# Second-pass store and refill schedule of the x_sb slots on the SP queue, regrouped from per-image alternation into bursts

A Trainium2 kernel in raw Bass, reviewed for correctness before it was run.

## The reference

~~~python
import numpy as np
import jax
import jax.numpy as jnp
def _softmax(x, axis=-1):
    return jax.nn.softmax(x, axis=axis)
def _gelu(x):
    return jax.nn.gelu(x, approximate=True)
def _silu(x):
    return jax.nn.silu(x)
def _sigmoid(x):
    return jax.nn.sigmoid(x)
def _layernorm(x, axis=-1, eps=1e-5):
    m = jnp.mean(x, axis=axis, keepdims=True)
    v = jnp.var(x, axis=axis, keepdims=True)
    return (x - m) / jnp.sqrt(v + eps)
def _scatter_add(tgt, idx, src, axis=0):
    return tgt.at[idx].add(src)
def _segment_sum(src, seg, n):
    return jax.ops.segment_sum(src, seg, n)
kernel_name = 'mk_conv_seq_d1_conv_nchw32_8a6eb4'
def setup_inputs(seed: int = 0):
    np.random.seed(seed)
    _w = jnp.asarray
    def _rec_inputs():
        import jax
        import jax.numpy as jnp
        _gk = jax.random.key(seed)
        x = -7.109e-05 + 0.9999 * jax.random.normal(jax.random.fold_in(_gk, 1), (8, 32, 512, 512), jnp.float32)
        return x
    x = _rec_inputs()
    def _L0_conv_setup():
        import jax, jax.numpy as jnp
        import numpy as np
        from jax import lax
        _H = np.array([0.11154074335008017, 0.4946238903983854, 0.7511339080215775, 0.3152503517092432, -0.22626469396516913, -0.12976686756709563, 0.09750160558707936, 0.02752286553001629, -0.031582039318031156, 0.0005538422009938016, 0.004777257511010651, -0.00107730108499558])
        _L = 12
        _RLO = _H
        _RHI = _H[::-1].copy()
        _RHI[1::2] *= -1.0
        _ANA = np.stack([_RLO, _RHI])
        _SYN = np.stack([_RLO[::-1], _RHI[::-1]])
        _LEVEL = 4
        def _afb1d(x, axis):
            x = jnp.moveaxis(x, axis, -1)
            N = x.shape[-1]
            out = (N + _L - 1) // 2
            p = 2 * (out - 1) - N + _L
            pad = [(0, 0)] * (x.ndim - 1) + [(p // 2, (p + 1) // 2)]
            xp = jnp.pad(x, pad, mode='symmetric')
            lead = xp.shape[:-1]
            xf = xp.reshape(-1, 1, xp.shape[-1])
            k = jnp.asarray(_ANA, x.dtype)[:, None, :]
            y = lax.conv_general_dilated(xf, k, (2,), 'VALID', dimension_numbers=('NCH', 'OIH', 'NCH'))
            y = y.reshape(*lead, 2, out)
            lo = jnp.moveaxis(y[..., 0, :], -1, axis)
            hi = jnp.moveaxis(y[..., 1, :], -1, axis)
            return (lo, hi)
        def _sfb1d(lo, hi, axis):
            lo = jnp.moveaxis(lo, axis, -1)
            hi = jnp.moveaxis(hi, axis, -1)
            lead = lo.shape[:-1]
            N = lo.shape[-1]
            xf = jnp.stack([lo.reshape(-1, N), hi.reshape(-1, N)], axis=1)
            k = jnp.asarray(_SYN, lo.dtype)[None, :, :]
            y = lax.conv_general_dilated(xf, k, (1,), [(1, 1)], lhs_dilation=(2,), dimension_numbers=('NCH', 'OIH', 'NCH'))
            y = y[:, 0].reshape(*lead, 2 * N + 2 - _L)
            return jnp.moveaxis(y, -1, axis)
        def _dwt2(x, J):
            ll, yh = (x, [])
            for _ in range(J):
                lo, hi = _afb1d(ll, -1)
                ll, lh = _afb1d(lo, -2)
                hl, hh = _afb1d(hi, -2)
                yh.append(jnp.stack([lh, hl, hh], axis=2))
            return (ll, yh)
        def _idwt2(yl, yh):
            ll = yl
            for h in yh[::-1]:
                if ll.shape[-2] > h.shape[-2]:
                    ll = ll[..., :-1, :]
                if ll.shape[-1] > h.shape[-1]:
                    ll = ll[..., :-1]
                lo = _sfb1d(ll, h[:, :, 0], -2)
                hi = _sfb1d(h[:, :, 1], h[:, :, 2], -2)
                ll = _sfb1d(lo, hi, -1)
            return ll
        key = jax.random.key(seed)
        k0, k1, k2 = jax.random.split(key, 3)
        B, CIN, COUT, HW = (8, 32, 32, 512)
        HC = 42
        scale = 1.0 / (CIN * COUT)
        x = jax.random.normal(k0, (B, CIN, HW, HW), dtype=jnp.float32)
        w_yl = scale * jax.random.uniform(k1, (CIN, COUT, HC, HC), dtype=jnp.float32)
        w_yh = scale * jax.random.uniform(k2, (CIN, COUT, 3, HC, HC), dtype=jnp.float32)
        return {'x': x, 'w_yl': w_yl, 'w_yh': w_yh}
    _L0_conv_all = _L0_conv_setup()
    _L0_conv_in = {k: v for k, v in _L0_conv_all.items() if k in ('w_yl', 'w_yh', )}
    del _L0_conv_all
    return {
        "x": x,
        "L0_conv_w_yl": _L0_conv_in["w_yl"],
        "L0_conv_w_yh": _L0_conv_in["w_yh"],
    }
def reference(x, L0_conv_w_yl, L0_conv_w_yh):
    import jax
    import jax.numpy as jnp
    def _L0_conv_ref(x, w_yl, w_yh):
        import jax, jax.numpy as jnp
        import numpy as np
        from jax import lax
        _H = np.array([0.11154074335008017, 0.4946238903983854, 0.7511339080215775, 0.3152503517092432, -0.22626469396516913, -0.12976686756709563, 0.09750160558707936, 0.02752286553001629, -0.031582039318031156, 0.0005538422009938016, 0.004777257511010651, -0.00107730108499558])
        _L = 12
        _RLO = _H
        _RHI = _H[::-1].copy()
        _RHI[1::2] *= -1.0
        _ANA = np.stack([_RLO, _RHI])
        _SYN = np.stack([_RLO[::-1], _RHI[::-1]])
        _LEVEL = 4
        def _afb1d(x, axis):
            x = jnp.moveaxis(x, axis, -1)
            N = x.shape[-1]
            out = (N + _L - 1) // 2
            p = 2 * (out - 1) - N + _L
            pad = [(0, 0)] * (x.ndim - 1) + [(p // 2, (p + 1) // 2)]
            xp = jnp.pad(x, pad, mode='symmetric')
            lead = xp.shape[:-1]
            xf = xp.reshape(-1, 1, xp.shape[-1])
            k = jnp.asarray(_ANA, x.dtype)[:, None, :]
            y = lax.conv_general_dilated(xf, k, (2,), 'VALID', dimension_numbers=('NCH', 'OIH', 'NCH'))
            y = y.reshape(*lead, 2, out)
            lo = jnp.moveaxis(y[..., 0, :], -1, axis)
            hi = jnp.moveaxis(y[..., 1, :], -1, axis)
            return (lo, hi)
        def _sfb1d(lo, hi, axis):
            lo = jnp.moveaxis(lo, axis, -1)
            hi = jnp.moveaxis(hi, axis, -1)
            lead = lo.shape[:-1]
            N = lo.shape[-1]
            xf = jnp.stack([lo.reshape(-1, N), hi.reshape(-1, N)], axis=1)
            k = jnp.asarray(_SYN, lo.dtype)[None, :, :]
            y = lax.conv_general_dilated(xf, k, (1,), [(1, 1)], lhs_dilation=(2,), dimension_numbers=('NCH', 'OIH', 'NCH'))
            y = y[:, 0].reshape(*lead, 2 * N + 2 - _L)
            return jnp.moveaxis(y, -1, axis)
        def _dwt2(x, J):
            ll, yh = (x, [])
            for _ in range(J):
                lo, hi = _afb1d(ll, -1)
                ll, lh = _afb1d(lo, -2)
                hl, hh = _afb1d(hi, -2)
                yh.append(jnp.stack([lh, hl, hh], axis=2))
            return (ll, yh)
        def _idwt2(yl, yh):
            ll = yl
            for h in yh[::-1]:
                if ll.shape[-2] > h.shape[-2]:
                    ll = ll[..., :-1, :]
                if ll.shape[-1] > h.shape[-1]:
                    ll = ll[..., :-1]
                lo = _sfb1d(ll, h[:, :, 0], -2)
                hi = _sfb1d(h[:, :, 1], h[:, :, 2], -2)
                ll = _sfb1d(lo, hi, -1)
            return ll
        yl, yh = _dwt2(x, _LEVEL)
        yl_out = jnp.einsum('bixy,ioxy->boxy', yl, w_yl)
        yh_out = yh[:-1] + [jnp.einsum('bicxy,iocxy->bocxy', yh[-1], w_yh)]
        return _idwt2(yl_out, yh_out)
    def _gn(v, G=16, eps=1e-5):
        B_, C_, H_, W_ = v.shape
        g = v.reshape(B_, G, C_ // G, H_, W_)
        m = jnp.mean(g, axis=(2, 3, 4), keepdims=True)
        s = jnp.var(g, axis=(2, 3, 4), keepdims=True)
        return ((g - m) / jnp.sqrt(s + eps)).reshape(v.shape)
    def _ln_c(v, eps=1e-6):
        m = jnp.mean(v, axis=1, keepdims=True)
        s = jnp.var(v, axis=1, keepdims=True)
        return (v - m) / jnp.sqrt(s + eps)
    def _ln_t(v, eps=1e-5):
        m = jnp.mean(v, axis=-1, keepdims=True)
        s = jnp.var(v, axis=-1, keepdims=True)
        return (v - m) / jnp.sqrt(s + eps)
    def _to_tokens(v):
        B_, C_, H_, W_ = v.shape
        return v.reshape(B_, C_, H_ * W_).transpose(0, 2, 1)
    def _from_tokens(t, like):
        B_, C_, H_, W_ = like.shape
        return t.transpose(0, 2, 1).reshape(B_, C_, H_, W_)
    x = _L0_conv_ref(x, L0_conv_w_yl, L0_conv_w_yh)
    return x
_drawn_inputs = setup_inputs
def setup_inputs(seed=0):
    import zlib
    import numpy as np
    out = dict(_drawn_inputs(seed))
    spreads = {}
    factors = {'L0_conv_w_yl': 200.0, 'L0_conv_w_yh': 200.0}
    for name, (base, spread) in spreads.items():
        noise = np.random.default_rng([zlib.crc32(name.encode()), seed]).standard_normal(out[name].shape)
        drawn = base * np.exp(spread * noise) if base else spread * noise
        out[name] = jnp.asarray(drawn.astype(out[name].dtype))
    for name, factor in factors.items():
        out[name] = (out[name] * factor).astype(out[name].dtype)
    return out
~~~

## The kernel before

This version passed the check below.

~~~python
from contextlib import ExitStack
import numpy as np
import concourse.bass as bass
from concourse import mybir
from concourse.alu_op_type import AluOpType as ALU
F32 = mybir.dt.float32
P = 128
BATCH, CHANNELS, SIZE = 8, 32, 512
IMAGES = BATCH * CHANNELS
ROW_RUN = SIZE // P
SEGS = SIZE // P
BANDS, COEFS = 2, 42
ROWS = BANDS * COEFS
NEAR, STEP3, TILE = 25, 16, 32
SLOTS = 8
TURNS = IMAGES // SLOTS
TURNS_BATCH = CHANNELS // SLOTS
GROUP = 4
HALVES = SLOTS // GROUP
Q = 4
LINES = ROWS // Q
STEPS = -(-LINES // 4)
FULL = LINES // 4
U = 14
PARTS = ROWS // U
WBUFS = 3
QB = Q * BATCH
W_CHUNK = U * 4 * CHANNELS
EARLY = 6
LO = np.array([0.11154074335008017, 0.4946238903983854, 0.7511339080215775, 0.3152503517092432,
               -0.22626469396516913, -0.12976686756709563, 0.09750160558707936, 0.02752286553001629,
               -0.031582039318031156, 0.0005538422009938016, 0.004777257511010651, -0.00107730108499558])
TAPS = len(LO)
HI = LO[::-1] * np.where(np.arange(TAPS) % 2, -1.0, 1.0)
LEVELS = 4
def analysis(n, taps):
    out = (n + TAPS - 1) // 2
    pad = (2 * (out - 1) - n + TAPS) // 2
    m = np.zeros((out, n))
    for r in range(out):
        for k in range(TAPS):
            c = 2 * r + k - pad
            c = -1 - c if c < 0 else c
            c = 2 * n - 1 - c if c >= n else c
            m[r, c] += taps[k]
    return m
def synthesis(n, taps):
    m = np.zeros((2 * n + 2 - TAPS, n))
    for s in range(m.shape[0]):
        for r in range(n):
            k = s + TAPS - 2 - 2 * r
            if 0 <= k < TAPS:
                m[s, r] = taps[k]
    return m
def low(levels):
    a, s, sizes = np.eye(SIZE), np.eye(SIZE), [SIZE]
    for _ in range(levels):
        a = analysis(sizes[-1], LO) @ a
        s = s @ synthesis(a.shape[0], LO)[:sizes[-1]]
        sizes.append(a.shape[0])
    return a, s, sizes[-1]
A3H, A4, A3W = 0, 128, 464
SW, SH, EYE, NEG = 592, 1104, 1616, 1744
CONSTS = NEG + 32
def constants():
    a, s, n = low(LEVELS - 1)
    last = np.concatenate([analysis(n, t) for t in (LO, HI)])
    back = np.concatenate([s @ synthesis(COEFS, t)[:n] for t in (LO, HI)], axis=1)
    c = np.zeros((P, CONSTS))
    for g in range(SEGS):
        part = slice(TILE * g, TILE * g + TILE)
        near = slice(STEP3 * g, STEP3 * g + NEAR)
        for r in range(ROW_RUN):
            at = A3H + TILE * r
            c[part, at:at + NEAR] = a[near, P * g + r:P * g + P:ROW_RUN].T
        for m in range(GROUP):
            turned = TILE * ((g + m) % SEGS)
            c[turned:turned + NEAR, A4 + ROWS * m:A4 + ROWS * (m + 1)] = last[:, near].T
        at = A3W + TILE * g
        c[:, at:at + NEAR] = a[near, P * g:P * g + P].T
    c[:ROWS, SW:SW + SIZE] = back.T
    for r in range(ROW_RUN):
        c[:ROWS, SH + P * r:SH + P * r + P] = back[r::ROW_RUN].T
    c[:, EYE:EYE + P] = np.eye(P)
    c[:, NEG:NEG + 32] = -np.tile(np.eye(32), (4, 1))
    return c.astype(np.float32)
def lines(v):
    return 4 if v < FULL else LINES - 4 * FULL
def wavelet_mix_kernel(nc, x, w_full, w_rest, consts, out):
    x_rows = x.rearrange("b i (p r) w -> (b i) p r w", r=ROW_RUN)
    out_rows = out.rearrange("b i (p r) w -> (b i) p r w", r=ROW_RUN)
    with ExitStack() as ctx:
        def sb(name, shape):
            return ctx.enter_context(nc.sbuf_tensor(name, shape, F32))
        def sem(name):
            return ctx.enter_context(nc.semaphore(name))
        def sems(name, n):
            return [sem(f"{name}{i}") for i in range(n)]
        const = sb("const", [P, CONSTS])
        x_sb = sb("x_sb", [P, SLOTS, ROW_RUN, SIZE])
        mix_sb = sb("mix_sb", [P, STEPS, BATCH, 4, ROWS])
        pick = sb("pick", [P, 2, ROWS])
        spread = sb("spread", [P, 2, SIZE])
        IMAGE = ROW_RUN * SIZE
        work = sb("work", [P, EARLY * IMAGE])
        along_h = work[:, 0:GROUP * SIZE].rearrange("p (m w) -> p m w", m=GROUP)
        at = GROUP * SIZE
        turned = work[:, at:at + SEGS * GROUP * ROWS].rearrange("p (k m r) -> p k m r", k=SEGS, m=GROUP)
        at += SEGS * GROUP * ROWS
        third = work[:, at:at + GROUP * ROWS]
        at += GROUP * ROWS
        coef = work[:, at:at + CHANNELS * ROWS].rearrange("p (r i) -> p r i", i=CHANNELS)
        used = at + CHANNELS * ROWS
        free = (EARLY * IMAGE - used) // IMAGE
        early = work[:, :].rearrange("p (a r w) -> p a r w", a=EARLY, r=ROW_RUN)
        early = [early[:, (e - free) % EARLY] for e in range(EARLY)]
        both = sb("both", [P, WBUFS * W_CHUNK + 2 * 4 * U * QB])
        w_sb = both[:, 0:WBUFS * W_CHUNK].rearrange("p (a n) -> p a n", a=WBUFS)
        at = WBUFS * W_CHUNK
        diag = both[:, at:at + 2 * 4 * U * QB].rearrange(
            "p (a l u n) -> p a l u n", a=2, l=4, u=U)
        delta = both[:, 0:2 * CHANNELS * ROWS].rearrange("p (a r) -> p a r", r=ROWS)
        assert 2 * CHANNELS * ROWS <= at
        stage = both[:, at:at + STEPS * Q * ROWS].rearrange("p (v r) -> p v r", v=STEPS)
        ps = ctx.enter_context(nc.psum_tensor("ps", [P, 8, 512], F32))
        const_loaded = sem("const_loaded")
        cleared = sem("cleared")
        diag_cleared = sem("diag_cleared")
        x_loaded = sems("x_loaded", SLOTS)
        h_done = sems("h_done", HALVES)
        h_begun = sem("h_begun")
        h_copied = sem("h_copied")
        t_done = sem("t_done")
        t_copied = sem("t_copied")
        w_done = sem("w_done")
        w_copied = sem("w_copied")
        c_done = sem("c_done")
        c_copied = sem("c_copied")
        m_done = sem("m_done")
        m_copied = sem("m_copied")
        w_loaded = sems("w_loaded", WBUFS)
        low_built = sems("low_built", 2)
        high_built = sems("high_built", 2)
        mixed = sems("mixed", 2)
        mixed_copied = sems("mixed_copied", 2)
        first_staged = sem("first_staged")
        staged = sem("staged")
        d_done = sem("d_done")
        d_copied = sem("d_copied")
        picked = sems("picked", 2)
        s_done = sems("s_done", 2)
        s_copied = sems("s_copied", 2)
        o_done = sems("o_done", 2)
        added = sems("added", 2)
        x_stored = sems("x_stored", SLOTS)
        early_loaded = sems("early_loaded", EARLY)
        early_stored = sem("early_stored")
        block = ctx.enter_context(nc.Block())
        @block.gpsimd
        def _(pool):
            nc.gpsimd.memset(mix_sb[:, FULL], 0.0).then_inc(cleared, 1)
            nc.gpsimd.memset(pick[:], 0.0).then_inc(cleared, 1)
            nc.gpsimd.memset(spread[:], 0.0).then_inc(cleared, 1)
        @block.sync
        def _(sp):
            sp.dma_start(const[:], consts).then_inc(const_loaded, 16)
            for c in range(SLOTS):
                sp.dma_start(x_sb[:, c], x_rows[c]).then_inc(x_loaded[c], 16)
            with sp.Fori(1, TURNS) as t:
                for c in range(SLOTS):
                    if c % GROUP == 0:
                        sp.wait_ge(h_done[c // GROUP], t)
                    sp.dma_start(x_sb[:, c], x_rows[SLOTS * t + c]).then_inc(x_loaded[c], 16)
            def load_w(c, v, weights):
                sp.dma_start(w_sb[:, c % WBUFS, 0:weights.shape[-1]], weights).then_inc(w_loaded[c % WBUFS], 16)
            def weights_used(c, v):
                sp.wait_ge(mixed[c % 2], PARTS // 2 * v + c // 2 + 2)
            def load_early(e):
                sp.dma_start(early[e], x_rows[IMAGES - 2 * SLOTS + e]).then_inc(early_loaded[e], 16)
            for c in range(WBUFS):
                load_w(c, 0, w_full[c])
            for e in range(free):
                load_early(e)
            for c in range(WBUFS, PARTS):
                weights_used(c - WBUFS, 0)
                load_w(c, 0, w_full[c])
                sp.wait_ge(m_done, STEPS * BATCH)
                load_early(free + c - WBUFS)
            with sp.Fori(1, FULL) as v:
                for c in range(PARTS):
                    if c < WBUFS:
                        weights_used(c + PARTS - WBUFS, v - 1)
                    else:
                        weights_used(c - WBUFS, v)
                    load_w(c, v, w_full[PARTS * v + c])
            for e in range(free + WBUFS, EARLY):
                load_early(e)
            for c in range(PARTS):
                if c < WBUFS:
                    weights_used(c + PARTS - WBUFS, FULL - 1)
                else:
                    weights_used(c - WBUFS, FULL)
                load_w(c, FULL, w_rest[c])
            def store(c, t, first):
                sp.wait_ge(added[1], SLOTS * t + c + 2)
                sp.dma_start(out_rows[first + c], x_sb[:, c]).then_inc(x_stored[c], 16)
            def refill(c, t, first):
                sp.wait_ge(x_stored[c], 16 * (t - (c < EARLY)))
                sp.dma_start(x_sb[:, c], x_rows[first + c]).then_inc(x_loaded[c], 16)
            for c in range(SLOTS):
                store(c, 0, IMAGES - SLOTS)
                if 2 <= c < 2 + EARLY:
                    refill(c - 2, 2, IMAGES - 3 * SLOTS)
                elif c >= 2:
                    refill(c - 2, 1, IMAGES - 2 * SLOTS)
            for c in range(SLOTS):
                if c < EARLY:
                    sp.wait_ge(added[1], SLOTS + c + 2)
                    sp.dma_start(out_rows[IMAGES - 2 * SLOTS + c], early[c]).then_inc(early_stored, 16)
                else:
                    store(c, 1, IMAGES - 2 * SLOTS)
                if c < 2:
                    refill(c + SLOTS - 2, 1, IMAGES - 2 * SLOTS)
                elif c >= 2 + EARLY:
                    refill(c - 2, 2, IMAGES - 3 * SLOTS)
            with sp.Fori(2, TURNS - 1) as t:
                first = t * -SLOTS + (IMAGES - SLOTS)
                after = t * -SLOTS + (IMAGES - 2 * SLOTS)
                for c in range(SLOTS):
                    store(c, t, first)
                    if c < 2:
                        refill(c + SLOTS - 2, t, first)
                    else:
                        refill(c - 2, t + 1, after)
            for c in range(SLOTS):
                store(c, TURNS - 1, 0)
                if c < 2:
                    refill(c + SLOTS - 2, TURNS - 1, 0)
            sp.wait_ge(early_stored, 16 * EARLY)
            for c in range(SLOTS):
                sp.wait_ge(x_stored[c], 16 * (TURNS - (c < EARLY)))
        @block.tensor
        def _(pe):
            for a in range(2):
                pe.sem_inc(mixed[a], 1)
                pe.sem_inc(o_done[a], 1)
            pe.wait_ge(const_loaded, 16)
            def h_stage(a, t):
                n = HALVES * t + a
                for m in range(GROUP):
                    pe.wait_ge(x_loaded[GROUP * a + m], 16 * (t + 1))
                pe.wait_ge(h_copied, GROUP * n)
                pe.sem_inc(h_begun, 1)
                for r in range(ROW_RUN):
                    for g in range(SEGS):
                        part = slice(TILE * g, TILE * g + TILE)
                        for m in range(GROUP):
                            to = TILE * ((g + m) % SEGS)
                            last = nc.tensor.matmul(ps[to:to + TILE, m], const[part, A3H + TILE * r:A3H + TILE * r + TILE],
                                                    x_sb[part, GROUP * a + m, r], start=r == 0, stop=r == ROW_RUN - 1)
                last.then_inc(h_done[a], 1)
            def turn_stage(a, t, m):
                n = GROUP * (HALVES * t + a) + m
                pe.wait_ge(h_copied, n + 1)
                if m >= 2:
                    pe.wait_ge(t_copied, n - 1)
                else:
                    pe.wait_ge(t_copied, GROUP * (HALVES * t + a))
                for k in range(SEGS):
                    last = nc.tensor.matmul(ps[:, 4 + m % 2, ROWS * k:ROWS * k + ROWS], along_h[:, m, P * k:P * k + P],
                                            const[:, A4 + ROWS * m:A4 + ROWS * (m + 1)], start=True, stop=True)
                last.then_inc(t_done, 1)
            def w_stage(n, after=None):
                pe.wait_ge(t_copied, GROUP * n + GROUP)
                if after is not None:
                    pe.wait_ge(m_copied, STEPS * after + STEPS)
                for k in range(SEGS):
                    at = A3W + TILE * k
                    last = nc.tensor.matmul(ps[TILE * k:TILE * k + TILE, 6, 0:GROUP * ROWS], const[:, at:at + TILE],
                                            turned[:, k].rearrange("p m r -> p (m r)"), start=True, stop=True)
                last.then_inc(w_done, 1)
            def last_stage(n):
                pe.wait_ge(w_copied, n + 1)
                pe.wait_ge(c_copied, n)
                nc.tensor.matmul(ps[0:ROWS, 7, 0:GROUP * ROWS], const[:, A4:A4 + ROWS], third,
                                 start=True, stop=True).then_inc(c_done, 1)
            def channels_stage(v, b):
                if v == 0:
                    pe.wait_ge(c_copied, CHANNELS // GROUP * (b + 1))
                if v >= 2:
                    pe.wait_ge(m_copied, STEPS * b + v - 1)
                for n in range(lines(v)):
                    h = Q * (4 * v + n)
                    last = nc.tensor.matmul(ps[:, 6 + v % 2, P * n:P * n + ROWS],
                                            coef[0:ROWS, h:h + Q].rearrange("p q i -> p (q i)"),
                                            const[0:ROWS, EYE:EYE + ROWS], start=True, stop=True, is_transpose=True)
                last.then_inc(m_done, 1)
            def turn1(t, first=False, batch=None):
                for a in range(HALVES):
                    n = HALVES * t + a
                    h_stage(a, t)
                    before = not first or a > 0
                    if before:
                        w_stage(n - 1, after=batch if a else None)
                    turn_stage(a, t, 0)
                    if before:
                        last_stage(n - 1)
                    for m in range(1, GROUP):
                        turn_stage(a, t, m)
                        if batch is not None and a == 0:
                            channels_stage(2 * m - 2, batch)
                            channels_stage(2 * m - 1, batch)
            turn1(0, first=True)
            with pe.Fori(1, TURNS_BATCH) as t:
                turn1(t)
            with pe.Fori(1, BATCH) as b:
                turn1(TURNS_BATCH * b, batch=b - 1)
                with pe.Fori(1, TURNS_BATCH) as r:
                    turn1(TURNS_BATCH * b + r)
            w_stage(HALVES * TURNS - 1)
            last_stage(HALVES * TURNS - 1)
            for v in range(STEPS):
                channels_stage(v, BATCH - 1)
            def mix(c, v, n):
                a, wb = c % 2, c % WBUFS
                w = w_sb[:, wb, 0:U * n * CHANNELS].rearrange("p (u l o) -> p u l o", u=U, l=n)
                pe.wait_ge(low_built[a], PARTS // 2 * v + c // 2 + 1)
                pe.wait_ge(high_built[a], PARTS // 2 * v + c // 2 + 1)
                pe.wait_ge(mixed_copied[a], PARTS // 2 * v + c // 2 + 1)
                for l in range(n):
                    nc.tensor.matmul(ps[32 * l:32 * l + 32, a, 0:U * QB], const[:, NEG:NEG + CHANNELS],
                                     diag[:, a, l].rearrange("p u n -> p (u n)"), start=True, stop=False)
                pe.wait_ge(w_loaded[wb], 16 * (PARTS // WBUFS * v + c // WBUFS + 1))
                for u in range(U):
                    for l in range(n):
                        last = nc.tensor.matmul(ps[32 * l:32 * l + 32, a, QB * u:QB * u + QB],
                                                w[:, u, l], diag[:, a, l, u], start=False, stop=u == U - 1)
                last.then_inc(mixed[a], 1)
            with pe.Fori(0, FULL) as v:
                for c in range(PARTS):
                    mix(c, v, 4)
            for c in range(PARTS):
                mix(c, FULL, lines(FULL))
            for a in range(2):
                pe.wait_ge(mixed_copied[a], STEPS * PARTS // 2 + 1)
            def coefs_stage(v, k, first=False):
                if first:
                    pe.wait_ge(first_staged, v + 1)
                else:
                    pe.wait_ge(staged, STEPS * (k - 1) + v + 1)
                if v >= 2:
                    pe.wait_ge(d_copied, STEPS * k + v - 1)
                for q in range(Q):
                    last = nc.tensor.matmul(ps[0:ROWS, 6 + v % 2, P * q:P * q + P],
                                            stage[:, v, ROWS * q:ROWS * (q + 1)], const[:, EYE:EYE + P],
                                            start=True, stop=True, is_transpose=True)
                last.then_inc(d_done, 1)
            def spread_stage(c, t):
                p, n = c % 2, SLOTS // 2 * t + c // 2
                pe.wait_ge(picked[p], n + 1)
                pe.wait_ge(s_copied[p], n + 1)
                nc.tensor.matmul(ps[0:ROWS, p], pick[:, p], const[:, SW:SW + SIZE],
                                 start=True, stop=True).then_inc(s_done[p], 1)
            def out_stage(c, t):
                p, n = c % 2, SLOTS * t + c
                pe.wait_ge(s_copied[p], SLOTS // 2 * t + c // 2 + 2)
                for half in range(2):
                    pe.wait_ge(added[half], n + 1)
                    for k in (2 * half, 2 * half + 1):
                        last = nc.tensor.matmul(ps[:, 2 + k], const[:, SH + P * k:SH + P * k + P], spread[:, p],
                                                start=True, stop=True)
                    last.then_inc(o_done[half], 1)
            def turn2(t, last=False, batch=None):
                for c in range(SLOTS):
                    if c < SLOTS - 1:
                        spread_stage(c + 1, t)
                    elif not last:
                        spread_stage(0, t + 1)
                    out_stage(c, t)
                    if batch is not None and 1 <= c <= 3:
                        coefs_stage(2 * (c - 1), batch)
                        coefs_stage(2 * (c - 1) + 1, batch)
            for v in range(STEPS):
                coefs_stage(v, 0, first=True)
            pe.wait_ge(cleared, 3)
            spread_stage(0, 0)
            with pe.Fori(0, BATCH - 1) as k:
                with pe.Fori(0, TURNS_BATCH - 1) as r:
                    turn2(TURNS_BATCH * k + r)
                turn2(TURNS_BATCH * k + TURNS_BATCH - 1, batch=k + 1)
            with pe.Fori(TURNS - TURNS_BATCH, TURNS - 1) as t:
                turn2(t)
            turn2(TURNS - 1, last=True)
        @block.scalar
        def _(act):
            for a in range(2):
                act.sem_inc(mixed_copied[a], 1)
                act.sem_inc(s_copied[a], 1)
            act.wait_ge(cleared, 3)
            def copy_h(a, t, m):
                act.wait_ge(h_done[a], t + 1)
                nc.scalar.copy(along_h[:, m], ps[:, m]).then_inc(h_copied, 1)
            def copy_c(n):
                i = (GROUP * n) & (CHANNELS - GROUP)
                act.wait_ge(c_done, n + 1)
                nc.scalar.copy(coef[0:ROWS, :, bass.ds(i, GROUP)],
                               ps[0:ROWS, 7, 0:GROUP * ROWS].rearrange("p (m r) -> p r m", m=GROUP),
                               ).then_inc(c_copied, 1)
            def copy_m(v, b):
                n = lines(v)
                act.wait_ge(m_done, STEPS * b + v + 1)
                nc.scalar.copy(mix_sb[:, v, b, 0:n],
                               ps[:, 6 + v % 2, 0:P * n].rearrange("p (l r) -> p l r", l=n)[:, :, 0:ROWS],
                               ).then_inc(m_copied, 1)
            def turn1(t, first=False, batch=None):
                for a in range(HALVES):
                    for m in range(GROUP):
                        copy_h(a, t, m)
                    if not first or a > 0:
                        copy_c(HALVES * t + a - 1)
                    if batch is not None and a == 0:
                        for v in range(STEPS):
                            copy_m(v, batch)
            turn1(0, first=True)
            with act.Fori(1, TURNS_BATCH) as t:
                turn1(t)
            with act.Fori(1, BATCH) as b:
                turn1(TURNS_BATCH * b, batch=b - 1)
                with act.Fori(1, TURNS_BATCH) as r:
                    turn1(TURNS_BATCH * b + r)
            copy_c(HALVES * TURNS - 1)
            for v in range(STEPS):
                copy_m(v, BATCH - 1)
            def build_high(c, v, n):
                a = c % 2
                act.wait_ge(mixed[a], PARTS // 2 * v + c // 2 + 1)
                for q in range(Q - 1, Q):
                    part = slice(32 * q, 32 * q + 32)
                    src = mix_sb[part, v, :, 0:n, U * c:U * c + U].rearrange("p b l u -> p l u b")
                    last = nc.scalar.copy(diag[part, a, 0:n, :, BATCH * q:BATCH * (q + 1)], src)
                last.then_inc(high_built[a], 1)
            def copy_mixed(c, v, n):
                a = c % 2
                act.wait_ge(mixed[a], PARTS // 2 * v + c // 2 + 2)
                nc.scalar.copy(mix_sb[0:32 * n, v, :, :, U * c:U * c + U],
                               ps[0:32 * n, a, 0:U * QB].rearrange("p (u q b) -> p b q u", q=Q, b=BATCH),
                               ).then_inc(mixed_copied[a], 1)
            act.wait_ge(diag_cleared, 1)
            act.wait_ge(m_copied, STEPS * BATCH)
            build_high(0, 0, 4)
            build_high(1, 0, 4)
            with act.Fori(0, FULL - 1) as v:
                for c in range(PARTS):
                    copy_mixed(c, v, 4)
                    build_high((c + 2) % PARTS, v + (c + 2) // PARTS, 4)
            for c in range(PARTS):
                copy_mixed(c, FULL - 1, 4)
                after = FULL - 1 + (c + 2) // PARTS
                build_high((c + 2) % PARTS, after, lines(after))
            for c in range(PARTS):
                copy_mixed(c, FULL, lines(FULL))
                if c + 2 < PARTS:
                    build_high(c + 2, FULL, lines(FULL))
            def copy_stage(v, k):
                nc.scalar.copy(stage[:, v], mix_sb[:, v, BATCH - 1 - k].rearrange("p q r -> p (q r)"),
                               ).then_inc(staged, 1)
            def copy_delta(v, k):
                n, h = lines(v), 4 * Q * v
                act.wait_ge(d_done, STEPS * k + v + 1)
                to = delta[0:ROWS, bass.ds(CHANNELS * (k & 1), CHANNELS), h:h + Q * n]
                of = ps[0:ROWS, 6 + v % 2].rearrange("p (q l o) -> p o l q", q=Q, l=4)[:, :, 0:n]
                nc.scalar.copy(to.rearrange("p o (l q) -> p o l q", q=Q), of).then_inc(d_copied, 1)
            def pick_image(c, t):
                p, n = c % 2, SLOTS // 2 * t + c // 2
                o = CHANNELS * ((t >> 2) & 1) + CHANNELS - SLOTS - SLOTS * (t & 3) + c
                act.wait_ge(s_done[p], n)
                nc.scalar.copy(pick[0:ROWS, p], delta[0:ROWS, o]).then_inc(picked[p], 1)
            def copy_spread(c, t):
                p, n = c % 2, SLOTS // 2 * t + c // 2
                act.wait_ge(s_done[p], n + 1)
                act.wait_ge(o_done[1], SLOTS * t + c)
                nc.scalar.copy(spread[0:ROWS, p], ps[0:ROWS, p]).then_inc(s_copied[p], 1)
            def turn2(t, last=False, batch=None):
                for c in range(SLOTS):
                    if batch is not None and 2 <= c <= 4:
                        copy_delta(2 * (c - 2), batch)
                        copy_delta(2 * (c - 2) + 1, batch)
                    if c < SLOTS - 2:
                        pick_image(c + 2, t)
                    elif not last:
                        if batch is not None and c == SLOTS - 2:
                            act.wait_ge(d_copied, STEPS * (batch + 1))
                        pick_image(c + 2 - SLOTS, t + 1)
                    if c < SLOTS - 1:
                        copy_spread(c + 1, t)
                    elif not last:
                        copy_spread(0, t + 1)
                    if batch is not None and c <= 2:
                        copy_stage(2 * c, batch)
                        copy_stage(2 * c + 1, batch)
            for v in range(STEPS):
                copy_delta(v, 0)
            act.wait_ge(d_copied, STEPS)
            pick_image(0, 0)
            pick_image(1, 0)
            copy_spread(0, 0)
            with act.Fori(0, BATCH - 1) as k:
                with act.Fori(0, TURNS_BATCH - 1) as r:
                    turn2(TURNS_BATCH * k + r)
                turn2(TURNS_BATCH * k + TURNS_BATCH - 1, batch=k + 1)
            with act.Fori(TURNS - TURNS_BATCH, TURNS - 1) as t:
                turn2(t)
            turn2(TURNS - 1, last=True)
        @block.vector
        def _(dve):
            for a in range(2):
                dve.sem_inc(added[a], 1)
            nc.vector.memset(diag[:], 0.0).then_inc(diag_cleared, 1)
            def copy_turned(a, t, m):
                dve.wait_ge(t_done, GROUP * (HALVES * t + a) + m + 1)
                nc.vector.tensor_copy(turned[:, :, m], ps[:, 4 + m % 2, 0:SEGS * ROWS].rearrange("p (k r) -> p k r", k=SEGS),
                                      ).then_inc(t_copied, 1)
            def copy_w(n):
                dve.wait_ge(w_done, n + 1)
                nc.vector.tensor_copy(third, ps[:, 6, 0:GROUP * ROWS]).then_inc(w_copied, 1)
            def turn1(t, first=False):
                for a in range(HALVES):
                    if not first or a > 0:
                        copy_w(HALVES * t + a - 1)
                    for m in range(GROUP):
                        copy_turned(a, t, m)
            turn1(0, first=True)
            with dve.Fori(1, TURNS) as t:
                turn1(t)
            copy_w(HALVES * TURNS - 1)
            def build_low(c, v, n):
                a = c % 2
                dve.wait_ge(mixed[a], PARTS // 2 * v + c // 2 + 1)
                for q in range(Q - 1):
                    part = slice(32 * q, 32 * q + 32)
                    src = mix_sb[part, v, :, 0:n, U * c:U * c + U].rearrange("p b l u -> p l u b")
                    last = nc.vector.tensor_copy(diag[part, a, 0:n, :, BATCH * q:BATCH * (q + 1)], src)
                last.then_inc(low_built[a], 1)
            dve.wait_ge(diag_cleared, 1)
            with dve.Fori(0, FULL) as v:
                dve.wait_ge(m_copied, STEPS * (BATCH - 1) + v + 1)
                for c in range(PARTS):
                    build_low(c, v, 4)
            dve.wait_ge(m_copied, STEPS * BATCH)
            for c in range(PARTS):
                build_low(c, FULL, lines(FULL))
            for a in range(2):
                dve.wait_ge(mixed_copied[a], STEPS * PARTS // 2 + 1)
            for v in range(STEPS):
                nc.vector.tensor_copy(stage[:, v], mix_sb[:, v, BATCH - 1].rearrange("p q r -> p (q r)"),
                                      ).then_inc(first_staged, 1)
            def add(c, t, rows):
                for half in range(2):
                    dve.wait_ge(o_done[half], SLOTS * t + c + 2)
                    part = rows[:, 2 * half:2 * half + 2]
                    nc.vector.tensor_tensor(part, ps[:, 2 + 2 * half:4 + 2 * half], part,
                                            ALU.add).then_inc(added[half], 1)
            for c in range(SLOTS):
                add(c, 0, x_sb[:, c])
            for c in range(SLOTS):
                if c < EARLY:
                    dve.wait_ge(early_loaded[c], 16)
                    add(c, 1, early[c])
                else:
                    dve.wait_ge(x_loaded[c], 16 * (TURNS + 1))
                    add(c, 1, x_sb[:, c])
            with dve.Fori(2, TURNS) as t:
                for c in range(SLOTS):
                    dve.wait_ge(x_loaded[c], 16 * (TURNS + t - (c < EARLY)))
                    add(c, t, x_sb[:, c])
def kernel(x, L0_conv_w_yl, L0_conv_w_yh):
    import concourse.bacc as bacc
    from concourse.bass_utils import run_bass_kernel_spmd
    w = np.concatenate([np.asarray(L0_conv_w_yl)[:, :, None], np.asarray(L0_conv_w_yh)], axis=2)
    w = w.reshape(CHANNELS, CHANNELS, BANDS, BANDS, COEFS, COEFS)
    w = w.transpose(0, 1, 3, 4, 2, 5).reshape(CHANNELS, CHANNELS, LINES, Q, PARTS, U)
    w = w.transpose(2, 4, 3, 0, 5, 1)
    full = w[:4 * FULL].reshape(FULL, 4, PARTS, P, U, CHANNELS).transpose(0, 2, 3, 4, 1, 5)
    full = np.ascontiguousarray(full.reshape(FULL * PARTS, P, U * 4 * CHANNELS))
    rest = np.ascontiguousarray(w[4 * FULL].reshape(PARTS, P, U * CHANNELS))
    arrays = {"x": np.ascontiguousarray(x), "w_full": full, "w_rest": rest, "consts": constants()}
    nc = bacc.Bacc("TRN2", target_bir_lowering=False, num_devices=1,
                   dynamic_dma_scratch_size=1024)
    args = [nc.dram_tensor(k, a.shape, F32, kind="ExternalInput").ap() for k, a in arrays.items()]
    out = nc.dram_tensor("out", (BATCH, CHANNELS, SIZE, SIZE), F32, kind="ExternalOutput").ap()
    wavelet_mix_kernel(nc, *args, out)
    r = run_bass_kernel_spmd(nc, [arrays], core_ids=[0])
    return r.results[0]["out"]
~~~

## The change

The second pass adds the wavelet result to each image in place, stores it, and refills the freed slot with an image of a later turn. The change groups this traffic into bursts of `BURST = 4`: four stores are issued, then the four slots stored one burst earlier are refilled. The SP queue therefore waits for stores that have had a whole burst to finish, and reads and writes of DRAM run in longer stretches. The first two turns keep their special handling of the six images held in `early`, and a helper `reload(c, t)` derives the image index from the turn.

~~~diff
--- before.py
+++ after.py
@@ -26,8 +26,9 @@
 WBUFS = 3
 QB = Q * BATCH
 W_CHUNK = U * 4 * CHANNELS
 EARLY = 6
+BURST = 4
 LO = np.array([0.11154074335008017, 0.4946238903983854, 0.7511339080215775, 0.3152503517092432,
                -0.22626469396516913, -0.12976686756709563, 0.09750160558707936, 0.02752286553001629,
                -0.031582039318031156, 0.0005538422009938016, 0.004777257511010651, -0.00107730108499558])
 TAPS = len(LO)
@@ -206,37 +207,45 @@
                 sp.dma_start(out_rows[first + c], x_sb[:, c]).then_inc(x_stored[c], 16)
             def refill(c, t, first):
                 sp.wait_ge(x_stored[c], 16 * (t - (c < EARLY)))
                 sp.dma_start(x_sb[:, c], x_rows[first + c]).then_inc(x_loaded[c], 16)
-            for c in range(SLOTS):
-                store(c, 0, IMAGES - SLOTS)
-                if 2 <= c < 2 + EARLY:
-                    refill(c - 2, 2, IMAGES - 3 * SLOTS)
-                elif c >= 2:
-                    refill(c - 2, 1, IMAGES - 2 * SLOTS)
-            for c in range(SLOTS):
-                if c < EARLY:
-                    sp.wait_ge(added[1], SLOTS + c + 2)
-                    sp.dma_start(out_rows[IMAGES - 2 * SLOTS + c], early[c]).then_inc(early_stored, 16)
-                else:
-                    store(c, 1, IMAGES - 2 * SLOTS)
-                if c < 2:
-                    refill(c + SLOTS - 2, 1, IMAGES - 2 * SLOTS)
-                elif c >= 2 + EARLY:
-                    refill(c - 2, 2, IMAGES - 3 * SLOTS)
+            def reload(c, t):
+                refill(c, t, IMAGES - SLOTS - SLOTS * t)
+            for c in range(0, SLOTS, BURST):
+                for d in range(c, c + BURST):
+                    store(d, 0, IMAGES - SLOTS)
+                for d in range(c - BURST, c):
+                    if d >= 0:
+                        reload(d, 2 if d < EARLY else 1)
+            for c in range(0, SLOTS, BURST):
+                for d in range(c, c + BURST):
+                    if d < EARLY:
+                        sp.wait_ge(added[1], SLOTS + d + 2)
+                        sp.dma_start(out_rows[IMAGES - 2 * SLOTS + d], early[d]).then_inc(early_stored, 16)
+                    else:
+                        store(d, 1, IMAGES - 2 * SLOTS)
+                for d in range(c - BURST, c):
+                    if d < 0:
+                        reload(d + SLOTS, 2 if d + SLOTS < EARLY else 1)
+                    elif d >= EARLY:
+                        reload(d, 2)
             with sp.Fori(2, TURNS - 1) as t:
                 first = t * -SLOTS + (IMAGES - SLOTS)
                 after = t * -SLOTS + (IMAGES - 2 * SLOTS)
-                for c in range(SLOTS):
-                    store(c, t, first)
-                    if c < 2:
-                        refill(c + SLOTS - 2, t, first)
-                    else:
-                        refill(c - 2, t + 1, after)
-            for c in range(SLOTS):
-                store(c, TURNS - 1, 0)
-                if c < 2:
-                    refill(c + SLOTS - 2, TURNS - 1, 0)
+                for c in range(0, SLOTS, BURST):
+                    for d in range(c, c + BURST):
+                        store(d, t, first)
+                    for d in range(c - BURST, c):
+                        if d < 0:
+                            refill(d + SLOTS, t, first)
+                        else:
+                            refill(d, t + 1, after)
+            for c in range(0, SLOTS, BURST):
+                for d in range(c, c + BURST):
+                    store(d, TURNS - 1, 0)
+                for d in range(c - BURST, c):
+                    if d < 0:
+                        refill(d + SLOTS, TURNS - 1, 0)
             sp.wait_ge(early_stored, 16 * EARLY)
             for c in range(SLOTS):
                 sp.wait_ge(x_stored[c], 16 * (TURNS - (c < EARLY)))
         @block.tensor
~~~

## The check

The check is the build for the chip, then a run in the instruction-level simulator with its race detector on. The run must end, and the outputs must be finite and agree with the reference within bounds. The ways it can end:

A. it passes
B. a data race: two accesses to the same memory (SBUF, PSUM or DRAM) that nothing orders, a PSUM bank conflict among them
C. a semaphore race: a wait that different increments can meet, or an increment or clear that is not ordered with a wait and can change what the wait sees
D. deadlock or hang: instructions wait on each other for ever, whether the build finds the cycle, the simulator stops, or the run times out
E. NaN or inf turns up in an output or on the way
F. wrong values: finite, but they differ from the reference by more than the check allows
G. a read of memory that was never written or still holds another tile's data, or an access out of bounds
H. the build refuses the kernel: no space, an operand or instruction that the hardware rules do not allow, or a check of the builder such as low-precision accumulation
I. the chip stops the program with an error

## The review, before the run

Only the SP program changes. The `x_sb` slots, `x_loaded`, `x_stored`, `added` and `early_stored` are therefore what must be counted again. PE, ACT, PSUM, the weights and the constants are untouched.

**Contract.** On DVE, turn 1 takes slots 0..5 from `early` and slots 6 and 7 from `x_sb` at `16 * (TURNS + 1)`. From turn 2 on, it waits for `16 * (TURNS + t - (c < EARLY))`. After the first pass each slot has 32 loads. Slots 0..5 thus need exactly one new load for turn 2 (the 33rd). Slots 6 and 7 need one for turn 1 and one for turn 2.

**Turn 0.** Stores 0..3, then stores 4..7, then `reload(0..3, 2)`. Each reload waits for `x_stored >= 16`, which the turn-0 store supplies. Safe.

**Turn 1.** After early stores 0..3, the `d < 0` branch covers slots 4..7: `reload(d + SLOTS, 2 if d + SLOTS < EARLY else 1)`. Slots 4 and 5 get their turn-2 image, and slots 6 and 7 their turn-1 image. In the second burst, `store(6, 1)` and `store(7, 1)` need adds whose loads are already issued, so there is no deadlock. The `elif d >= EARLY` branch never fires, because d is 0..3.

**Loop, t = 2.** After `store(0..3, 2)`, the code runs `refill(d + SLOTS, t, first)` for slots 4, 5, 6 and 7.
- Slots 6 and 7 are right: they need `x_stored >= 32`, given by their turn-1 stores.
- Slots 4 and 5 were already loaded for turn 2 in the turn-1 block, so they are loaded a second time.
- The guard is `sp.wait_ge(x_stored[c], 16 * (t - (c < EARLY)))`, which is 16*(2-1) = 16. The turn-0 store met it long ago, so it does not hold the copy back.

The old code did not do this. It refilled slots 0..5 for turn 2 during turn 0, and its loop head refilled only slots 6 and 7 for the current turn.

**What orders the second load of slot 4.** SP has last waited in `store(3, 2)` for `added[1] >= 16 + 3 + 2 = 21`, meaning slot 3 of turn 2 is added. DVE is then free to start `add(4, 2, x_sb[:, 4])`, because `x_loaded[4] >= 16 * 33` was met by the first load.
- The second DMA writes `x_sb[:, 4]` while the in-place `tensor_tensor` reads and writes it, with no wait between them.
- `added[1] >= 21` says nothing about the turn-2 add of slot 4.
- `store(4, 2)` follows on `added[1] >= 22` and can read bytes still being written.
- Slot 5 repeats all of this.

**Semaphore effect.** `x_loaded[4]` and `x_loaded[5]` run 16 ahead from here on. At t = 3 the wait for 16*34 can be met by the duplicate instead of by `refill(4, 3)`. This is a semaphore fault as well. The turn-2 DVE wait should already pass on the first load, though, so the duplicate's write to the slot should meet the race detector first. If nothing stopped the run, the duplicate could put raw x over the sum and the output would be wrong.

**Checked safe.**
- In the steady loop for t ≥ 3, slots 4..7 refill at trip t on stores from t-1, and slots 0..3 refill for t+1 on stores from t.
- In the tail, slots 4..7 are refilled for turn 31, and no refill past it is issued.
- Final `x_stored` counts are 31 for slots 0..5 and 32 for slots 6 and 7, matching the last waits.
- `early_stored` gets six increments of 16.
- `IMAGES - SLOTS - SLOTS * t` gives the old bases for t = 1 and t = 2.
- Nothing waits on a load not yet issued, so no hang appears.
- No new shape, allocation, dtype or operand rule is involved.

The least trusted place is the seam between the turn-1 block and the first loop trip, for slots 4 and 5, the part of the second burst that lies below `EARLY = 6`.

Chances: A 0.03, B 0.75, C 0.15, D 0.02, E 0.01, F 0.03, G 0.005, H 0.005, I 0.00.

Forecast: B

## The result

The version failed with a data race.

~~~text
RaceCondition: Single-core race (core 0)
READ(x_sb) without proper synchronization with prior op WRITE(x_sb) that updates x_loaded4 to 544, but this READ only waited on x_loaded4 >= 528. The prior op is SDMA packets on HWDGE queue of SP (qSPDynamicHW) engines 0,1,2,3,4,5,6,7,8,9,10,11,12,13,14,15 (#327 on engine 0).
Prior Instruction I-338 :  SP DMACopy out=[dt.float32@x_sb_set+8192:[[16384, 128], [1, 2048]], R64[SP_bcreg0_lo:SP_bcreg0_hi]] in=[dt.float32@x_set:R[SP_tmp_336][[2048, 128], [1, 2048]], R64[SP_bcreg0_lo:SP_bcreg0_hi]] queue=qSPDynamicHW mode=Copy oob_is_err=True cce_op=AluOpType.bypass single_packet=False ant_dge_precooked=True  update:S[x_loaded4]+=16
Current Instruction I-4017 : DVE TensorTensor wait:S[o_done0]>=R[DVE_tmp_4014] out=[dt.float32@x_sb_set+8192:[[16384, 128], [1, 1024]]] in=[dt.float32@ps_set+1024:[[4096, 128], [1, 1024]], dt.float32@x_sb_set+8192:[[16384, 128], [1, 1024]]] op=AluOpType.add  update:S[added0]++1
~~~

## The repair

A later version passed the same check. Against the failing version:

~~~diff
--- before.py
+++ after.py
@@ -228,17 +228,20 @@
                         reload(d + SLOTS, 2 if d + SLOTS < EARLY else 1)
                     elif d >= EARLY:
                         reload(d, 2)
-            with sp.Fori(2, TURNS - 1) as t:
+            def turn(t, loaded=()):
                 first = t * -SLOTS + (IMAGES - SLOTS)
                 after = t * -SLOTS + (IMAGES - 2 * SLOTS)
                 for c in range(0, SLOTS, BURST):
                     for d in range(c, c + BURST):
                         store(d, t, first)
                     for d in range(c - BURST, c):
-                        if d < 0:
+                        if d >= 0:
+                            refill(d, t + 1, after)
+                        elif d + SLOTS not in loaded:
                             refill(d + SLOTS, t, first)
-                        else:
-                            refill(d, t + 1, after)
+            turn(2, loaded=range(BURST, EARLY))
+            with sp.Fori(3, TURNS - 1) as t:
+                turn(t)
             for c in range(0, SLOTS, BURST):
                 for d in range(c, c + BURST):
                     store(d, TURNS - 1, 0)
~~~

## Which parts matter

Each of these was run through the same check:

- only the part of the repair at lines 231 to 231 (from `with sp.Fori(2, TURNS - 1) as t:`) of the failing version: deadlocked ("DeadlockException: Deadlock detected! / simulate(): machine quiescent with 21 timeline(s) still parked — deadlock: /   core 0 I-2018: parked on DeviceAcquire { device: Engine { engine: PE, component: WAIT_STAGE }, role: OTHER, parts: DeviceParts { mask: 65535, mode: 0 } }")

## Why

**The fault.** Slots 4 and 5 are loaded twice for turn 2. The turn-1 block already loads them there, through `reload(d + SLOTS, 2 if d + SLOTS < EARLY else 1)`. The first trip of `with sp.Fori(2, TURNS - 1) as t:` then reaches `refill(d + SLOTS, t, first)` for all of slots 4..7. For slots 6 and 7 this is their first turn-2 load. For slots 4 and 5 it is a duplicate. The old loop head refilled only slots 6 and 7 (`if c < 2`), which are exactly the slots with `c >= EARLY`. With `BURST = 4` the head covers slots 4..7 and so reaches below `EARLY = 6`.

**The numbers in the message.**
- A partition row of `x_sb` is 8*4*512 = 16384 elements and a slot is 2048, so offset 8192 is slot 4.
- The first pass gives the slot 32 loads, or 512. `reload(4, 2)` makes 528, and the duplicate makes 544.
- DVE waits for `16 * (TURNS + t - (c < EARLY))`, which at t = 2 is 16*(32 + 2 - 1) = 528. The read is therefore turn 2, slot 4. Its 1024 elements beside `ps_set+1024`, which is bank 2, make it half 0.

**Order of events.**
- SP passes `store(3, 2)` on `added[1]` >= 21 and issues the duplicate. Its own guard asks for `x_stored[4]` >= 16*(2 - 1) = 16, met by the turn-0 store, so it holds nothing back.
- `added[half]` >= 21, beside the `s_copied` wait, also lets PE start the matmuls for slot 4.
- DVE waits for `o_done[0]` >= 22 and for `x_loaded[4]` >= 528 (33 loads); neither wait needs the duplicate. It then reads and writes the slot in place, with nothing ordering it against the DMA.

**The repair.** Trip 2 is taken out of the loop as `turn(2, loaded=range(BURST, EARLY))`, and the refill stands under `elif d + SLOTS not in loaded:`. Together they omit the duplicates of slots 4 and 5. `with sp.Fori(3, TURNS - 1) as t:` keeps the remaining trips as they were. Swapping the `d >= 0` and `d < 0` branches changes nothing by itself.

This is a cure. Slots 4 and 5 now get 32 + 1 + 28 + 1 = 62 loads, and the last DVE wait is 16*(32 + 31 - 1) = 16*62. In the failing version they got 63. The next write of slot 4 is `refill(4, 3)`. It waits for `x_stored[4]` >= 32, and so for the turn-2 store, which itself waits for the turn-2 add.

**The run of one part.** Replacing line 231 alone turns the loop body into a function that is never called, so trips 2..30 vanish.
- In SP code order the next wait that cannot be met is the tail's `store(0, TURNS - 1)`, which asks for `added[1]` >= 8*31 + 2 = 250.
- The refill of slot 6 stands after it in the tail.
- On DVE, `add(6, 2, ...)` asks for 34 loads of slot 6. It has 33, so `added[1]` stays at 1 + 16 + 6 = 23.

SP thus waits for DVE, and DVE waits for a load that stands behind SP's wait. By this count the deadlock shows that the line needs the two calls that go with it. It does not test the race by itself.

**Not settled.** The report names slot 4 alone, so it shows nothing about slot 5. At t = 3 the wait for 544 could be met by the duplicate instead of by `refill(4, 3)`, and no run shows how the checker treats that.

## On a chip

By the code it can do harm. The duplicate brings raw x for the same image, so if it lands after the add and before the store has read the slot, the stored image loses its wavelet sum; the load count that is 16 too high can also let later turns add before their load has landed. This rests on the waits in the code and on the Trainium skill's page "DMA: Bandwidth & Descriptors", by which a completion semaphore is the ordering an author has; no chip run is shown, so how often it would happen is open.

## The review in hindsight

The review chose the right letter and the right place. The deciding step was to set the loads already issued against the loop head: "Slots 4 and 5 were already loaded for turn 2 in the turn-1 block, so they are loaded a second time." It then worked out that the refill guard was only 16, and so closed one thing that could have held the copy back. Its figures of 16*33 for the wait and one load ahead are the 528 and 544 of the message.

One step is thin: "DVE is then free to start `add(4, 2, x_sb[:, 4])`". The add also waits for `o_done[half]`, at 22, from matmuls that PE starts once `added` reaches 21. The conclusion stands, because those matmuls do not touch `x_sb` or wait for the DMA, but the wait should have been named and closed.

## What to carry to other kernels

When a schedule is regrouped, list for each slot every load issued in the special opening turns and in the first trip of the steady loop, with the turn each is meant for, and compare the running total up to each turn, earlier loads included, with the consumer's wait for that turn. A load count one too high is a fault just as one too low is: the consumer's wait can already be met, and the extra write can fall on data in use. Look hardest where a new group size (here 4) does not line up with an old boundary (here 6). Check also that a refill's guard names the last use of the slot, because a guard met turns earlier does not order the refill after the uses that came since.
